# A change to a kernel

A Trainium2 kernel in raw Bass. Each change is traced through the code before it is run; then its result is given, and at the end why.

## The inputs

From the reference program:

~~~python
kernel_name = 'mk_recurrent_d1_jaxref_r4_25e84b'
~~~

The reference program's inputs, by name, type and shape:

~~~text
L0_attn_hidden_states: float32 [4, 512, 1024]
L0_attn_in_proj_w: float32 [10304, 1024]
L0_attn_conv_weight: float32 [6144, 4]
L0_attn_conv_bias: float32 [6144]
L0_attn_dt_bias: float32 [64]
L0_attn_A_log: float32 [64]
L0_attn_D: float32 [64]
L0_attn_norm_weight: float32 [4096]
L0_attn_out_proj_w: float32 [1024, 4096]
L0_ffn_W_res: float32 [16, 1024]
L0_ffn_W_pre: float32 [4, 1024]
L0_ffn_W_post: float32 [4, 1024]
L0_ffn_H_res_base: float32 [4, 4]
L0_ffn_H_pre_base: float32 [4]
L0_ffn_H_post_base: float32 [4]
L0_ffn_gate: float32 [1]
L0_ffn_W_branch: float32 [256, 256]
~~~

## The kernel

This version passes the check below. Parts that the changes do not touch are left out, as marked.

~~~python
from contextlib import ExitStack
import concourse.bass as bass
from concourse import mybir
F32 = mybir.dt.float32
F32R = mybir.dt.float32r
ALU = mybir.AluOpType
ACT = mybir.ActivationFunctionType
AX = mybir.AxisListType
P = 128
TOKENS, DM = 2048, 1024
SEQ = 512
HALF = 1024
HALVES = TOKENS // HALF
SEQS = HALF // SEQ
NT = HALF // P
CHUNKS = SEQ // P
KT = DM // P
HEADS, HD, GROUPS = 64, 64, 8
HPG = HEADS // GROUPS
GC = HPG * HD
XT = GC // P
INNER = HEADS * HD
CONV_TILES = XT + 2
TILES = CONV_TILES + XT
SLOTS = TILES * SEQS
CONV_SLOTS = CONV_TILES * SEQS
GATE_SLOTS = XT * SEQS
OT = INNER // P
STREAMS, CW = 4, 256
SMALL = HEADS + STREAMS * STREAMS + 2 * STREAMS
LN_EPS, NORM_EPS, RMS_EPS = 1e-5, 1e-5, 1.1920929e-07
TAU = 0.1
SINKHORN = 50
LOG_ZERO = -110.0
def need(eng, sem, value):
    if isinstance(value, int) and value <= 0:
        return
    eng.wait_ge(sem, value)
def chunk_tile(k):
    return CHUNKS * (k % SEQS) + k // SEQS
class Core:
    def __init__(self, nc, ctx, dram):
        self.nc, self.dram = nc, dram
        self.phase_sems = []
        def sb(name, shape, dt=F32):
            return ctx.enter_context(nc.sbuf_tensor(name, shape, dt))
        self.bank = [ctx.enter_context(nc.psum_tensor(f"bank{i}", [P, 512], F32)) for i in range(8)]
# ... lines 48 to 55 left out
    def semaphore(self, name):
        self.phase_sems.append(self.nc.alloc_semaphore(name=name))
        return self.phase_sems[-1]
    def end_phase(self):
        self.nc.all_engine_barrier()
        self.nc.clear_and_free_semaphores(self.phase_sems)
        self.phase_sems = []
        self.nc.all_engine_barrier()
def prefetch_x(sp, d, mix, half, loaded):
    for t in range(XT):
        sp.dma_start(mix.xbc[:, t, :], d["x"][half * NT + t]).then_inc(loaded, 16)
class Mixer:
    def __init__(self, nc, ctx):
        def sb(name, shape, dt=F32):
            return ctx.enter_context(nc.sbuf_tensor(name, shape, dt))
        self.conv_w = sb("conv_w", [P, GROUPS, CONV_TILES, 5])
        self.norm_w = sb("norm_w", [P, GROUPS, XT])
        self.d_all = sb("d_all", [P, HEADS])
        self.a_neg = sb("a_neg", [P, HEADS])
        self.x_hi = sb("x_hi", [P, KT, HALF], F32R)
        self.x_lo = sb("x_lo", [P, KT, HALF], F32R)
        self.xbc = sb("xbc", [P, CONV_TILES, HALF])
        self.dt = sb("dt", [P, NT, HEADS])
        self.cum = sb("cum", [P, NT, HEADS])
        self.exp_cum = sb("exp_cum", [P, NT, HEADS])
        self.decay = sb("decay", [P, NT, HEADS])
        self.exp_last = sb("exp_last", [P, NT, HEADS])
START = CONV_SLOTS
MULT = CONV_SLOTS + 1
TURN = SLOTS
DRAIN = 2
FILL = {2 * NT - 5: (0, 4), 2 * NT: (4, KT)}
EARLY_TURN = 4
def mixer_block(nc, core, mix, half):
    d = core.dram
    bank_proj = core.bank[0:2]
    bank_x, bank_bg, bank_y, bank_inter, bank_state, bank_turn = core.bank[2:8]
    with ExitStack() as ctx:
        def sb(name, shape, dt=F32):
            return ctx.enter_context(nc.sbuf_tensor(f"{name}_{half}", shape, dt))
        def sem(name):
            return core.semaphore(f"{name}_{half}")
# ... lines 98 to 105 left out
        cum_b = sb("cum_b", [P, 2, HPG, P])
        attn = sb("attn", [P, 2, HPG, P])
        bc = sb("bc", [P, P])
# ... lines 109 to 127 left out
        def flat(t):
            return t[:, :, :].rearrange("p a b -> p (a b)")
# ... lines 130 to 143 left out
        LG = SMALL - HEADS
# ... lines 145 to 158 left out
        summed, cum_copied, decay_step = sem("summed"), sem("cum_copied"), sem("decay_step")
        cum_turned, cum_hm_copied, cum_stored = sem("cum_turned"), sem("cum_hm_copied"), sem("cum_stored")
        lg_step, lg_exp = sem("lg_step"), sem("lg_exp")
        bx_done, mix_step, mix_turned, mix_copied = sem("bx_done"), sem("mix_step"), sem("mix_turned"), sem("mix_copied")
        branch_done, branch_copied = sem("branch_done"), sem("branch_copied")
        branch_stored = [sem("branch_stored0"), sem("branch_stored1")]
        w_loaded = [sem("w_loaded0"), sem("w_loaded1")]
        w_hi_done, w_split = sem("w_hi_done"), sem("w_split")
        proj_done, conv_taken, gate_taken = sem("proj_done"), sem("conv_taken"), sem("gate_taken")
        tap_done, conv_step, tanh_done, silu_done = sem("tap_done"), sem("conv_step"), sem("tanh_done"), sem("silu_done")
        gate_done = sem("gate_done")
        cum_loaded = [sem("cum_loaded0"), sem("cum_loaded1")]
        diff_done, exp_done, bc_done, dtx_done = sem("diff_done"), sem("exp_done"), sem("bc_done"), sem("dtx_done")
        dx_done, b_copied, dec_done, attn_done = sem("dx_done"), sem("b_copied"), sem("dec_done"), sem("attn_done")
        started, multiplied, y_turned = sem("started"), sem("multiplied"), sem("y_turned")
        inter_step, y_done, state_step, state_done = sem("inter_step"), sem("y_done"), sem("state_step"), sem("state_done")
        squared, nvar_done, rstd_done, yn_done = sem("squared"), sem("nvar_done"), sem("nrstd_done"), sem("yn_done")
        gated = sem("gated")
        inter_hi, inter_lo = sem("inter_hi"), sem("inter_lo")
        dec_high, dec_low = sem("dec_high"), sem("dec_low")
        stored = [sem("stored0"), sem("stored1")]
        x_ahead = sem("x_ahead")
# ... lines 181 to 185 left out
        MOVES = NT - SEQS
        def heads(ap):
            return ap.rearrange("p (h c) -> p h c", c=HD)
        def turn_bank(k, drain):
            return bank_proj[0] if drain and k % 2 else bank_turn
        def per_head(table, k, g):
            return table[:, chunk_tile(k), bass.ds(g * HPG, HPG)].unsqueeze(2).to_broadcast([P, HPG, HD])
        def groups(eng, step):
            step(0, True, False)
            step(1, False, False)
            with eng.Fori(2, GROUPS - 1) as g:
                step(g, False, False)
            step(GROUPS - 1, False, True)
        def tail_of(g, s, first):
            if first:
                return None, None, None
            return g - 1, (NT - 1 if s == MULT + NT - 1 - SLOTS else None), (s if s < NT else None)
        @block.sync
        def _(sp):
            def load_w(g, m):
                n = TILES * g + m
                need(sp, w_split, n - 1)
                sp.dma_start(w_raw[:, m % 2, :, :], d["w_in"][g, m]).then_inc(w_loaded[m % 2], 16)
            def store(g, k):
                sp.wait_ge(gated, NT * g + k + 1)
                t = chunk_tile(k)
                sp.dma_start(d["y"][half, bass.ds(g * XT, XT), :, t * P:(t + 1) * P].rearrange("k p i -> p k i"),
                             gate[:, :, t * P:(t + 1) * P]).then_inc(stored[k % 2], 16)
            def load_bx(t):
                if t >= 2:
                    sp.wait_ge(mix_step, 3 * (t - 1))
                else:
                    sp.wait_ge(small_copied, 2)
                sp.dma_start(bx[t % 2], d["x"][half * NT + t]).then_inc(bx_loaded[t % 2], 16)
            def step(g, first, last):
                for s in range(SLOTS):
                    if first and s < NT:
                        load_bx(s)
                    if not first and s < NT:
                        store(g - 1, s)
                    if s % 2 == 0:
                        ahead = s // 2 + 3
                        if ahead < TILES:
                            load_w(g, ahead)
                        elif not last:
                            load_w(g + 1, ahead - TILES)
            def load_x(t):
                sp.wait_ge(turned, 2 * (t - XT) + 2)
                sp.dma_start(xt[:, t % XT, :], d["x"][half * NT + t]).then_inc(x_loaded[t % XT], 16)
# ... lines 235 to 266 left out
            def decayed(g, k):
                pool.wait_ge(dtx_done, NT * g + k + 1)
                need(pool, dec_low, MOVES * g + k)
                pool.tensor_tensor(heads(dtx_dec[:, :]), heads(dtx[:, k % 2, :]),
                                   per_head(mix.decay, k, g), ALU.mult).then_inc(dec_done, 1)
            def decayed_low(g, k):
                pool.wait_ge(b_copied, MOVES * g + k + 1)
                pool.tensor_tensor(b_lo[:, :], b_tok[:, :], b_hi[:, :].bitcast(F32), ALU.subtract)
                pool.wait_ge(dec_high, MOVES * g + k + 1)
                pool.tensor_tensor(dec_lo[:, :], dtx_dec[:, :], dec_hi[:, :].bitcast(F32),
                                   ALU.subtract).then_inc(dec_low, 1)
            def inter_low(g, k):
                pool.wait_ge(inter_hi, (NT - SEQS) * g + k - SEQS + 1)
                toks = slice(chunk_tile(k) * P, (chunk_tile(k) + 1) * P)
                pool.tensor_tensor(c_lo[:, :], xbc[:, XT + 1, toks], c_hi[:, :].bitcast(F32), ALU.subtract)
                pool.tensor_tensor(st_lo[:, :], state[:, k % 2, :], st_hi[:, :].bitcast(F32),
                                   ALU.subtract).then_inc(inter_lo, 1)
            def norm(g, k):
                pool.wait_ge(squared, NT * g + k + 1)
                pool.tensor_tensor(var_eps[:, k % 2:k % 2 + 1], ssq[:, k % 2:k % 2 + 1], eps[:, :],
                                   ALU.add).then_inc(nvar_done, 1)
                pool.wait_ge(nvar_done, NT * g + k + 1)
                need(pool, yn_done, NT * g + k - 1)
                pool.tensor_tensor(rstd[:, k % 2:k % 2 + 1], var_eps[:, k % 2:k % 2 + 1], core.neg_half[:, 0:1],
                                   ALU.pow).then_inc(rstd_done, 1)
            def make_masks():
                pool.memset(core.ident[:, :], 0.0).then_inc(masks, 1)
                pool.memset(core.causal[:, :], 1.0).then_inc(masks, 1)
                pool.memset(core.neg_half[:, :], -0.5).then_inc(masks, 1)
                pool.wait_ge(masks, 3)
                pool.affine_select(out=core.ident[:, :], in_=core.ident[:, :], compare_op=ALU.not_equal,
                                   fill=1.0, base=0, pattern=[[-1, P]], channel_multiplier=1).then_inc(masks, 1)
                pool.affine_select(out=core.causal[:, :], in_=core.causal[:, :], compare_op=ALU.is_ge,
                                   fill=0.0, base=0, pattern=[[1, P]], channel_multiplier=-1).then_inc(masks, 1)
# ... lines 301 to 320 left out
            def mix_streams(t):
                pool.wait_ge(bx_done, t + 1)
                pool.wait_ge(lg_step, 9)
                need(pool, mix_turned, t - 1)
                streams = bx[t % 2].rearrange("p (s c) -> p s c", c=CW)
                weights = sm[:, t, 0, :].unsqueeze(2).to_broadcast([P, STREAMS, CW])
                pool.tensor_tensor(streams, streams, weights, ALU.mult).then_inc(mix_step, 1)
                pool.wait_ge(mix_step, 3 * t + 1)
                pool.tensor_tensor(bx[t % 2][:, 0:2 * CW], bx[t % 2][:, 0:2 * CW], bx[t % 2][:, 2 * CW:],
                                   ALU.add).then_inc(mix_step, 1)
                pool.wait_ge(mix_step, 3 * t + 2)
                pool.tensor_tensor(mixed[t % 2], bx[t % 2][:, 0:CW], bx[t % 2][:, CW:2 * CW], ALU.add).then_inc(mix_step, 1)
# ... lines 333 to 358 left out
        def _(act):
            def split_hi(g, m):
                n = TILES * g + m
                act.wait_ge(w_loaded[m % 2], 16 * ((TILES // 2) * g + m // 2 + 1))
                need(act, proj_done, SLOTS * g + 2 * (m - 1))
                act.activation(w_hi[m % 2][:, :, :], w_raw[:, m % 2, :, :], ACT.Copy).then_inc(w_hi_done, 1)
            def split_next_hi(g, s, last):
                if s % 2 == 0:
                    m = s // 2 + 1
                    if m < TILES:
                        split_hi(g, m)
                    elif not last:
                        split_hi(g + 1, 0)
            def tap(g, s):
                act.wait_ge(proj_done, SLOTS * g + s + 1)
                need(act, silu_done, CONV_SLOTS * g + s - 1)
                act.wait_ge(tap_ready, g + 1)
                m = s // 2
                act.activation(acc[:, s % 2, :], bank_proj[s % 2][:, :], ACT.Identity,
                               bias=tap_par[:, m, 1:2], scale=tap_par[:, m, 0:1]).then_inc(tap_done, 1)
            def tap_params(g):
                act.activation(tap_par[:, :, :], mix.conv_w[:, g, :, 3:5], ACT.Copy).then_inc(tap_ready, 1)
            def tanh(g, s):
                act.wait_ge(conv_taken, CONV_SLOTS * g + s + 1)
                act.activation(th[:, s % 2, :], acc[:, s % 2, :], ACT.Tanh).then_inc(tanh_done, 1)
            def gate_in(g, s):
# ... lines 385 to 389 left out
                else:
                    act.wait_ge(gate_done, GATE_SLOTS * g + v - 1)
                if v == 0:
                    for i in range(2):
                        need(act, stored[i], 16 * (NT // 2) * g)
                act.activation(th[:, s % 2, :], bank_proj[s % 2][:, :], ACT.Tanh, scale=0.5).then_inc(tanh_done, 1)
                act.activation(gate[:, t, q * SEQ:(q + 1) * SEQ], bank_proj[s % 2][:, :], ACT.Identity,
                               scale=mix.norm_w[:, g, t:t + 1]).then_inc(gate_taken, 1)
            def load_cum(g, k):
                need(act, diff_done, NT * g + k - 1)
                act.dma_start(cum_b[:, k % 2, :, :],
                              d["cum"][half, chunk_tile(k), bass.ds(g * HPG, HPG), :].partition_broadcast(P)
                              ).then_inc(cum_loaded[k % 2], 16)
            def exps(g, k):
                act.wait_ge(diff_done, NT * g + k + 1)
                act.activation(attn[:, k % 2, :, :], attn[:, k % 2, :, :], ACT.Exp).then_inc(exp_done, 1)
            def b_tokens(g, k):
                act.wait_ge(bc_done, NT * g + k + 1)
                need(act, multiplied, NT * g + k)
                need(act, dec_low, MOVES * g + k)
                act.activation(b_tok[:, :], bank_bg[:, 0:P], ACT.Copy)
                act.activation(b_hi[:, :], bank_bg[:, 0:P], ACT.Copy).then_inc(b_copied, 1)
            def decayed_high(g, k):
                act.wait_ge(dec_done, MOVES * g + k + 1)
                need(act, multiplied, NT * g + k)
                act.activation(dec_hi[:, :], dtx_dec[:, :], ACT.Copy).then_inc(dec_high, 1)
            def square(g, k):
                act.wait_ge(y_done, NT * g + k + 1)
                need(act, y_turned, NT * (g - 1) + k + 1)
                act.activation(yn[:, k, :], y[:, :], ACT.Square, scale=GC ** -0.5,
                               accum_out=ssq[:, k % 2:k % 2 + 1]).then_inc(squared, 1)
            def inter_high(g, k):
                act.wait_ge(multiplied, NT * g + k)
                act.wait_ge(state_done, MOVES * g + k - SEQS + 1)
                toks = slice(chunk_tile(k) * P, (chunk_tile(k) + 1) * P)
                act.activation(c_hi[:, :], xbc[:, XT + 1, toks], ACT.Copy)
                act.activation(st_hi[:, :], state[:, k % 2, :], ACT.Copy).then_inc(inter_hi, 1)
            def scale_y(g, k):
                act.wait_ge(rstd_done, NT * g + k + 1)
                act.activation(yn[:, k, :], y[:, :], ACT.Copy, scale=rstd[:, k % 2:k % 2 + 1]).then_inc(yn_done, 1)
            def high(n):
                t, h = divmod(n, 2)
                act.wait_ge(turned, n + 1)
                act.activation(mix.x_hi[:, 4 * h:4 * h + 4, t * P:(t + 1) * P],
                               core.bank[2 + n % 4][:, :].rearrange("p (k c) -> p k c", c=P), ACT.Copy).then_inc(hi_done, 1)
            def by_token(bank):
                return bank[:, :].rearrange("p (t h) -> p t h", h=HEADS)
            def early(s):
                if s == 2:
                    act.wait_ge(lg_step, 6)
                    act.activation(sm, sm, ACT.Exp).then_inc(lg_exp, 1)
                    act.wait_ge(z_done, 2)
                    act.activation(soft, z, ACT.Abs).then_inc(soft_step, 1)
                    act.wait_ge(soft_step, 1)
                    act.activation(soft, soft, ACT.Exp, scale=-1.0).then_inc(soft_step, 1)
                    act.wait_ge(soft_step, 2)
                    act.activation(soft, soft, ACT.Ln, bias=1.0).then_inc(soft_step, 1)
                if s == 5:
                    act.wait_ge(summed, 2)
                    act.activation(mix.cum[:, :, :], by_token(bank_y), ACT.Copy).then_inc(cum_copied, 1)
                    act.activation(mix.exp_cum[:, :, :], by_token(bank_y), ACT.Exp)
                    act.activation(mix.exp_last[:, :, :], by_token(bank_inter), ACT.Exp).then_inc(cum_copied, 1)
                if s == 7:
                    act.wait_ge(decay_step, 1)
                    act.activation(mix.decay[:, :, :], mix.decay[:, :, :], ACT.Exp).then_inc(decay_step, 1)
                    act.wait_ge(cum_turned, 2)
                    for i in range(2):
                        act.activation(cum_hm[:, i * 512:(i + 1) * 512], core.bank[6 + i][0:HEADS, :],
                                       ACT.Copy).then_inc(cum_hm_copied, 1)
                    act.wait_ge(cum_hm_copied, 2)
                    act.dma_start(d["cum"][half].rearrange("t h i -> h t i"),
                                  cum_hm.rearrange("h (t i) -> h t i", i=P)).then_inc(cum_stored, 16)
                t = s - EARLY_TURN - 1
                if 0 <= t < NT:
                    act.wait_ge(branch_done, t + 1)
                    if t >= 2:
                        act.wait_ge(branch_stored[t % 2], 16 * (t // 2))
                    act.activation(branch[t % 2], bank_bg[:, 0:CW], ACT.Copy).then_inc(branch_copied, 1)
                    act.wait_ge(branch_copied, t + 1)
                    act.dma_start(d["branch"][half, :, t, :], branch[t % 2]).then_inc(branch_stored[t % 2], 16)
                t = s - EARLY_TURN
                if 0 <= t < NT:
                    act.wait_ge(mix_turned, t + 1)
                    need(act, branch_done, t - 1)
                    act.activation(mixed_t[t % 2], bank_x[:, 0:CW], ACT.Copy).then_inc(mix_copied, 1)
            def step(g, first, last):
                for s in range(SLOTS):
# ... lines 477 to 491 left out
                    if mult is not None:
                        square(before, mult)
                        scale_y(before, mult)
                    if s in ((10, 11) if first else (4, 5)):
                        if first:
                            act.wait_ge(cum_stored, 16)
                        load_cum(g, s % 2)
                    if START <= s:
                        k = s - START
                        exps(g, k)
                        split_next_hi(g, s, last)
                        if k < NT - 2:
                            load_cum(g, k + 2)
                        if k >= SEQS:
                            inter_high(g, k)
                        if k:
                            square(g, k - 1)
                        if k < MOVES:
                            b_tokens(g, k)
                        if k:
# ... lines 512 to 514 left out
            for t in range(NT):
                high(2 * t)
                high(2 * t + 1)
                if t == 3 and first_half:
                    act.wait_ge(params_loaded, 80)
                    act.activation(mix.a_neg[:, :], mix.a_neg[:, :], ACT.Exp).then_inc(a_exp, 1)
                if t == 0:
                    act.wait_ge(small_loaded, 16)
                    act.activation(small_hi, small_raw, ACT.Copy).then_inc(small_step, 1)
                if t == 3:
                    split_hi(0, 0)
# ... lines 526 to 528 left out
            for q in range(SEQS):
                act.wait_ge(small_done, SEQS * (q + 1))
                act.activation(small[:, q * SEQ:(q + 1) * SEQ], core.bank[6 + q][0:SMALL, :], ACT.Copy).then_inc(small_copied, 1)
            groups(act, step)
            square(GROUPS - 1, NT - 1)
            scale_y(GROUPS - 1, NT - 1)
        @block.vector
        def _(dve):
            def split_lo(g, m):
                dve.wait_ge(w_hi_done, TILES * g + m + 1)
                need(dve, proj_done, SLOTS * g + 2 * (m - 1))
                dve.tensor_tensor(w_lo[m % 2][:, :, :], w_raw[:, m % 2, :, :], w_hi[m % 2][:, :, :].bitcast(F32),
                                  ALU.subtract).then_inc(w_split, 1)
            def split_next_lo(g, s, last):
                if s % 2 == 0:
                    m = s // 2 + 1
                    if m < TILES:
                        split_lo(g, m)
                    elif not last:
                        split_lo(g + 1, 0)
            def conv(g, s):
                m = s // 2
                dve.wait_ge(tap_done, CONV_SLOTS * g + s + 1)
                for back in (1, 2, 3):
                    if back > 1:
                        dve.wait_ge(conv_step, 2 * (CONV_SLOTS * g + s) + back - 1)
                    dve.scalar_tensor_tensor(acc[:, s % 2, back:], bank_proj[s % 2][:, 0:SEQ - back],
                                             mix.conv_w[:, g, m, 3 - back:4 - back], acc[:, s % 2, back:],
                                             ALU.mult, ALU.add).then_inc(conv_taken if back == 3 else conv_step, 1)
            def silu(g, s):
                m, q = divmod(s, SEQS)
                dve.wait_ge(tanh_done, SLOTS * g + s + 1)
                if s == 0:
                    need(dve, started, NT * g)
                if m == CONV_TILES - 1:
                    need(dve, multiplied, NT * g)
                dve.scalar_tensor_tensor(xbc[:, m, q * SEQ:(q + 1) * SEQ], th[:, s % 2, :], 1.0, acc[:, s % 2, :],
                                         ALU.add, ALU.mult).then_inc(silu_done, 1)
            def gate_silu(g, s):
                v = s - CONV_SLOTS
                t, q = divmod(v, SEQS)
                dve.wait_ge(gate_taken, GATE_SLOTS * g + v + 1)
                dve.scalar_tensor_tensor(gate[:, t, q * SEQ:(q + 1) * SEQ], th[:, s % 2, :], 1.0,
                                         gate[:, t, q * SEQ:(q + 1) * SEQ], ALU.add, ALU.mult).then_inc(gate_done, 1)
            def diffs(g, k):
                dve.wait_ge(cum_loaded[k % 2], 16 * ((NT // 2) * g + k // 2 + 1))
                need(dve, multiplied, NT * g + k - 1)
                for h in range(HPG):
                    op = dve.tensor_scalar(attn[:, k % 2, h, :], cum_b[:, k % 2, h, :],
                                           mix.cum[:, chunk_tile(k), bass.ds(g * HPG + h, 1)], 0.0,
                                           ALU.subtract, ALU.min)
                op.then_inc(diff_done, 1)
            def after_start(g, k):
                dve.wait_ge(started, NT * g + k + 1)
                dve.tensor_tensor(bc[:, :], bank_bg[:, P:2 * P], core.causal[:, :], ALU.mult).then_inc(bc_done, 1)
                need(dve, multiplied, NT * g + k - 1)
                dve.tensor_tensor(heads(dtx[:, k % 2, :]), heads(bank_x[:, :]), per_head(mix.dt, k, g),
                                  ALU.mult).then_inc(dtx_done, 1)
                dve.wait_ge(exp_done, NT * g + k + 1)
                dve.wait_ge(bc_done, NT * g + k + 1)
                dve.tensor_tensor(attn[:, k % 2, :, :], attn[:, k % 2, :, :],
                                  bc[:, :].unsqueeze(1).to_broadcast([P, HPG, P]), ALU.mult).then_inc(attn_done, 1)
                dve.tensor_tensor(heads(dx[:, :]), heads(bank_x[:, :]),
                                  mix.d_all[:, bass.ds(g * HPG, HPG)].unsqueeze(2).to_broadcast([P, HPG, HD]),
                                  ALU.mult).then_inc(dx_done, 1)
            def after_mult(g, k):
                dve.wait_ge(multiplied, NT * g + k + 1)
                need(dve, yn_done, NT * g + k)
                yk = y[:, :]
                if k < SEQS:
                    dve.wait_ge(dx_done, NT * g + k + 1)
                    dve.tensor_tensor(yk, bank_y[:, :], dx[:, :], ALU.add).then_inc(y_done, 1)
                    dve.tensor_copy(state[:, k % 2, :], bank_state[:, :]).then_inc(state_done, 1)
                    return
                at = 2 * (MOVES * g + k - SEQS)
                dve.tensor_tensor(heads(yk), heads(bank_inter[:, :]), per_head(mix.exp_cum, k, g),
                                  ALU.mult).then_inc(inter_step, 1)
                if k < MOVES:
                    dve.wait_ge(state_done, MOVES * g + k - SEQS + 1)
                    dve.tensor_tensor(heads(state[:, k % 2, :]), heads(state[:, k % 2, :]), per_head(mix.exp_last, k, g),
                                      ALU.mult).then_inc(state_step, 1)
                dve.wait_ge(inter_step, at + 1)
                dve.tensor_tensor(yk, yk, bank_y[:, :], ALU.add).then_inc(inter_step, 1)
                if k < MOVES:
                    dve.wait_ge(state_step, (MOVES - SEQS) * g + k - SEQS + 1)
                    dve.tensor_tensor(state[:, k % 2, :], state[:, k % 2, :], bank_state[:, :],
                                      ALU.add).then_inc(state_done, 1)
                dve.wait_ge(inter_step, at + 2)
                dve.wait_ge(dx_done, NT * g + k + 1)
                dve.tensor_tensor(yk, yk, dx[:, :], ALU.add).then_inc(y_done, 1)
            def gate_y(g, k, drain=False):
                t = chunk_tile(k)
                dve.wait_ge(y_turned, NT * g + k + 1)
                dve.wait_ge(gate_done, GATE_SLOTS * (g + 1))
                gate_k = gate[:, :, t * P:(t + 1) * P]
                dve.tensor_tensor(gate_k, turn_bank(k, drain)[:, :].rearrange("p (k i) -> p k i", i=P), gate_k,
                                  ALU.mult).then_inc(gated, 1)
            def low(n):
                t, h = divmod(n, 2)
                dve.wait_ge(hi_done, n + 1)
                dve.tensor_tensor(mix.x_lo[:, 4 * h:4 * h + 4, t * P:(t + 1) * P],
                                  core.bank[2 + n % 4][:, :].rearrange("p (k c) -> p k c", c=P),
                                  mix.x_hi[:, 4 * h:4 * h + 4, t * P:(t + 1) * P].bitcast(F32),
                                  ALU.subtract).then_inc(lo_done, 1)
            def front():
                for t in range(NT):
# ... lines 635 to 663 left out
            def over_tiles(row, n):
                return row.unsqueeze(1).to_broadcast([P, NT // 2, n])
            def early(s):
                if s == 1:
                    dve.wait_ge(rows_loaded, 32)
                    for i, b in enumerate((bank_x, bank_bg)):
                        part = b[:, 0:4 * SMALL].rearrange("p (t c) -> p t c", c=SMALL)
                        tiles = slice(4 * i, 4 * i + 4)
                        dve.wait_ge(to_tokens, i + 1)
                        dve.tensor_tensor(z[:, tiles, :], part[:, :, 0:HEADS], over_tiles(dt_bias, HEADS),
                                          ALU.add).then_inc(z_done, 1)
                        if i == 0:
                            dve.wait_ge(rms_step, 4)
                        dve.tensor_tensor(logits[:, tiles, :], part[:, :, HEADS:],
                                          rms[:, tiles].unsqueeze(2).to_broadcast([P, NT // 2, LG]),
                                          ALU.mult).then_inc(lg_step, 1)
                    dve.wait_ge(lg_step, 2)
                    dve.tensor_tensor(logits, logits, base.unsqueeze(1).to_broadcast([P, NT, LG]),
                                      ALU.add).then_inc(lg_step, 1)
                    dve.wait_ge(lg_step, 3)
                    two = logits[:, :, STREAMS * STREAMS:].rearrange("p t (w s) -> p t w s", s=STREAMS)
                    dve.tensor_copy(core.res_logits[:, half * NT:(half + 1) * NT, :], logits[:, :, 0:STREAMS * STREAMS])
                    dve.tensor_reduce(sm_max, two, AX.X, ALU.max).then_inc(lg_step, 1)
                    dve.wait_ge(lg_step, 4)
                    dve.tensor_tensor(sm, two, sm_max.unsqueeze(3).to_broadcast([P, NT, 2, STREAMS]),
                                      ALU.subtract).then_inc(lg_step, 2)
                if s == 2:
                    dve.wait_ge(z_done, 2)
                    dve.tensor_scalar(mix.dt[:, :, :], z, 0.0, None, ALU.max).then_inc(dt_step, 1)
                    dve.wait_ge(lg_exp, 1)
                    dve.tensor_reduce(sm_sum, sm, AX.X, ALU.add).then_inc(lg_step, 1)
                    dve.wait_ge(lg_step, 7)
                    dve.reciprocal(sm_sum, sm_sum).then_inc(lg_step, 1)
                    dve.wait_ge(lg_step, 8)
                    dve.tensor_tensor(sm, sm, sm_sum.unsqueeze(3).to_broadcast([P, NT, 2, STREAMS]),
                                      ALU.mult).then_inc(lg_step, 1)
                    dve.wait_ge(lg_step, 9)
                    dve.tensor_copy(core.h_post[:, half * NT:(half + 1) * NT, :], sm[:, :, 1, :])
                if s == 3:
                    dve.wait_ge(dt_step, 1)
                    dve.wait_ge(soft_step, 3)
                    dve.tensor_tensor(mix.dt[:, :, :], mix.dt[:, :, :], soft, ALU.add).then_inc(dt_step, 1)
                    dve.wait_ge(dt_step, 2)
                    dve.tensor_tensor(decays, mix.dt[:, :, :], mix.a_neg[:, :].unsqueeze(1).to_broadcast([P, NT, HEADS]),
                                      ALU.mult).then_inc(dt_step, 1)
                    dve.wait_ge(dt_step, 3)
                    dve.tensor_scalar(decays, decays, LOG_ZERO, None, ALU.max).then_inc(dt_step, 1)
                if s == 6:
                    dve.wait_ge(cum_copied, 2)
                    dve.tensor_tensor(mix.decay[:, :, :], bank_inter[:, :].rearrange("p (t h) -> p t h", h=HEADS),
                                      mix.cum[:, :, :], ALU.subtract).then_inc(decay_step, 1)
                t = s - 2
                if 0 <= t < NT:
                    dve.wait_ge(bx_loaded[t % 2], 16 * (t // 2 + 1))
                    dve.tensor_scalar(bx[t % 2], bx[t % 2], mv[:, t, 0:1],
                                      core.rstd[:, half * NT + t:half * NT + t + 1],
                                      ALU.subtract, ALU.mult).then_inc(bx_done, 1)
                if s == START:
                    for i in range(2):
                        dve.wait_ge(branch_stored[i], 16 * NT // 2)
            def step(g, first, last):
                for s in range(SLOTS):
                    before, mult, turn = tail_of(g, s, first)
                    if s < START:
                        split_next_lo(g, s, last)
                    elif s > START:
                        diffs(g, s - START)
                    if first:
                        early(s)
                    if s < CONV_SLOTS:
                        conv(g, s)
                        if s:
                            silu(g, s - 1)
                    else:
                        if s == CONV_SLOTS:
                            silu(g, s - 1)
                            diffs(g, 0)
                        gate_silu(g, s)
                    if mult is not None:
                        after_mult(before, mult)
                    if turn is not None:
                        gate_y(before, turn)
                    if START <= s:
                        k = s - START
                        if k:
                            after_mult(g, k - 1)
# ... lines 750 to 758 left out
        def _(pe):
            def project(g, s, part=(0, KT)):
# ... lines 761 to 775 left out
                if part[1] == KT:
                    mm.then_inc(proj_done, 1)
            def start(g, k):
                t = chunk_tile(k)
                toks = slice(t * P, (t + 1) * P)
                pe.wait_ge(silu_done, CONV_SLOTS * (g + 1))
                need(pe, dx_done, NT * g + k)
                need(pe, bc_done, NT * g + k)
                need(pe, b_copied, MOVES * g + min(k, MOVES))
                for c in range(XT):
                    pe.transpose(bank_x[:, c * P:(c + 1) * P], xbc[:, c, toks], core.ident[:, :])
                pe.transpose(bank_bg[:, 0:P], xbc[:, XT, toks], core.ident[:, :])
                pe.matmul(bank_bg[:, P:2 * P], xbc[:, XT, toks], xbc[:, XT + 1, toks],
                          start=True, stop=True).then_inc(started, 1)
            def mult(g, k):
                t = chunk_tile(k)
                pe.wait_ge(attn_done, NT * g + k + 1)
                pe.wait_ge(dtx_done, NT * g + k + 1)
                need(pe, y_done, NT * g + k)
                need(pe, state_done, MOVES * g + min(k, MOVES))
# ... lines 796 to 809 left out
            def turn(g, k, drain=False):
                pe.wait_ge(yn_done, NT * g + k + 1)
                if drain:
                    pe.wait_ge(gate_taken, GATE_SLOTS * GROUPS)
                    need(pe, gated, NT * g + k - 1)
                else:
                    need(pe, gated, NT * g + k)
                for c in range(XT):
                    mm = pe.transpose(turn_bank(k, drain)[:, c * P:(c + 1) * P], yn[:, k, c * P:(c + 1) * P], core.ident[:, :])
                mm.then_inc(y_turned, 1)
            def front():
                pair = 2 * P
                def small_products(n):
                    pe.wait_ge(lo_done, 4 * n + 4)
                    pe.wait_ge(small_step, 2)
                    toks = slice(n * pair, (n + 1) * pair)
                    out = core.bank[6 + n // 2][0:SMALL, (n % 2) * pair:(n % 2 + 1) * pair]
                    for k in range(KT):
                        pe.matmul(out, small_hi[:, k, :], mix.x_hi[:, k, toks], start=(k == 0), stop=False)
                        pe.matmul(out, small_hi[:, k, :], mix.x_lo[:, k, toks], start=False, stop=False)
                        mm = pe.matmul(out, small_lo[:, k, :], mix.x_hi[:, k, toks], start=False, stop=(k == KT - 1))
                    mm.then_inc(small_done, 1)
                if first_half:
                    pe.wait_ge(masks, 5)
                for n in range(2 * NT):
# ... lines 835 to 837 left out
                    for k in range(4):
                        mm = pe.transpose(core.bank[2 + n % 4][:, k * P:(k + 1) * P],
                                          xt[:, t % XT, (4 * h + k) * P:(4 * h + k + 1) * P], core.ident[:, :])
                    mm.then_inc(turned, 1)
                    if n % 4 == 1 and n > 4:
                        small_products(n // 4 - 1)
# ... lines 844 to 847 left out
            def small_to_tokens():
                pe.wait_ge(small_copied, 2)
                for i, b in enumerate((bank_x, bank_bg)):
                    for t in range(4 * i, 4 * i + 4):
                        mm = pe.transpose(b[:, (t % 4) * SMALL:(t % 4 + 1) * SMALL],
                                          small[:, t * P:(t + 1) * P], core.ident[0:SMALL, 0:SMALL])
                    mm.then_inc(to_tokens, 1)
            def early(s):
                if s == 4:
                    pe.wait_ge(dt_step, 4)
                    pe.wait_ge(constants, 2)
                    pe.matmul(bank_y[:, :], core.causal[:, :], decays.rearrange("p t h -> p (t h)"),
                              start=True, stop=True).then_inc(summed, 1)
                    pe.matmul(bank_inter[:, :], ones, decays.rearrange("p t h -> p (t h)"),
                              start=True, stop=True).then_inc(summed, 1)
                if s == 6:
                    pe.wait_ge(cum_copied, 2)
                    for i in range(2):
                        for t in range(4 * i, 4 * i + 4):
                            mm = pe.transpose(core.bank[6 + i][0:HEADS, (t % 4) * P:(t % 4 + 1) * P], mix.cum[:, t, :],
                                              core.ident[:, :])
                        mm.then_inc(cum_turned, 1)
                t = s - EARLY_TURN
                if 0 <= t < NT:
                    if t == 0:
                        pe.wait_ge(branch_w_loaded, 16)
                    pe.wait_ge(mix_copied, t + 1)
                    need(pe, branch_copied, t)
                    for c in range(2):
                        mm = pe.matmul(bank_bg[:, 0:CW], mixed_t[t % 2][:, c * P:(c + 1) * P],
                                       w_branch[:, c, :], start=(c == 0), stop=(c == 1))
                    mm.then_inc(branch_done, 1)
            def turn_mixed(t):
                pe.wait_ge(mix_step, 3 * (t + 1))
                pe.wait_ge(lg_step, 2)
                need(pe, mix_copied, t)
                for c in range(2):
                    mm = pe.transpose(bank_x[:, c * P:(c + 1) * P], mixed[t % 2][:, c * P:(c + 1) * P], core.ident[:, :])
                mm.then_inc(mix_turned, 1)
            def step(g, first, last):
                for s in range(SLOTS):
                    before, mult_k, turn_k = tail_of(g, s, first)
# ... lines 890 to 917 left out
def output_block(nc, core):
    d = core.dram
    bank = core.bank
    NS = STREAMS
    PASSES = 2 * HALVES
    ROWS = 2 * NT
    with ExitStack() as ctx:
        def sb(name, shape, dt=F32):
            return ctx.enter_context(nc.sbuf_tensor(name, shape, dt))
        def sem(name):
            return core.semaphore(name)
# ... lines 929 to 962 left out
        TURNS = OT // 2 - 2
        SK_TURNS = (TURNS, (SINKHORN - 1) // 2 - TURNS)
        SK_AHEAD = SINKHORN - 1 - 2 * sum(SK_TURNS)
# ... lines 966 to 984 left out
        F_PARTS = ((0, 6), (6, 14), (14, NS * NS), (0, 0))
        def tile_steps(eng, p, one, part):
            def turn(i, last):
                for q in range(4):
                    if not (last and q == 3):
                        one(p, 2 * i + (q + 1) // 2, (q + 1) % 2)
                    elif p + 1 < PASSES:
                        one(p + 1, 0, 0)
                    part((p - 2) * NT + i, i, p, q, last)
            with eng.Fori(0, NT - 1) as i:
                turn(i, False)
            turn(NT - 1, True)
        @block.sync
        def _(sp):
            def load(p, i, j):
                need(sp, k_split, OT * p + 2 * i + j - 1)
                sp.dma_start(y_raw[:, j, :], d["y"][p // 2, 2 * i + j]).then_inc(k_loaded[j], 16)
                sp.dma_start(w_raw[:, j, :], d["w_out"][p % 2, 2 * i + j]).then_inc(k_loaded[j], 16)
            for p in range(2):
                k_steps(sp, p, load)
            def load_tile(n, i, p, part):
                if part < 2:
                    half = slice(part * 512, (part + 1) * 512)
                    sp.dma_start(xq[:, half], d["x"][n][:, half]).then_inc(tile_loaded, 16)
                else:
                    sp.dma_start(br[:, :], d["branch"][p - 2, :, i, :]).then_inc(tile_loaded, 16)
            def tile(n, i, p, q, last):
                if q and not (last and p == PASSES - 1):
                    sp.wait_ge(tile_xn, n + 1)
                    sp.wait_ge(post_done, NS * n + NS)
                    load_tile(n + 1, 0 if last else i + 1, p + 1 if last else p, q - 1)
# ... lines 1016 to 1046 left out
            def split_hi(p, i, j):
                kk = OT * p + 2 * i + j
                act.wait_ge(k_loaded[j], 32 * ((OT // 2) * p + i + 1))
                need(act, k_done, kk - 1)
                act.activation(y_hi[j][:, :], y_raw[:, j, :], ACT.Copy)
                act.activation(w_hi[j][:, :], w_raw[:, j, :], ACT.Copy).then_inc(k_hi, 1)
            def evacuate(p):
                act.wait_ge(k_done, OT * (p + 1))
                if p == 2:
                    act.wait_ge(s_mul, NT)
                for t in range(0, NT, 2):
                    act.activation(s_sb[:, t, (p % 2) * 512:(p % 2 + 1) * 512], bank[t][:, :],
                                   ACT.Copy).then_inc(evacuated[0], 1)
# ... lines 1060 to 1074 left out
            def guarded():
                act.wait_ge(guard_step, 3)
                act.activation(mat_e[:, :, :, :], mat[:, :, :, :], ACT.Exp).then_inc(guard_act, 1)
                act.wait_ge(guard_step, 4)
                act.activation(tot[:, :, :], tot[:, :, :], ACT.Ln).then_inc(guard_act, 1)
                act.wait_ge(guard_step, 7)
                act.activation(mat[:, :, :, :], mat[:, :, :, :], ACT.Exp).then_inc(guard_act, 1)
# ... lines 1082 to 1094 left out
            def split_lo(p, i, j):
                kk = OT * p + 2 * i + j
                dve.wait_ge(k_hi, kk + 1)
                need(dve, k_done, kk - 1)
                dve.tensor_tensor(y_lo[j][:, :], y_raw[:, j, :], y_hi[j][:, :].bitcast(F32), ALU.subtract)
                dve.tensor_tensor(w_lo[j][:, :], w_raw[:, j, :], w_hi[j][:, :].bitcast(F32), ALU.subtract).then_inc(k_split, 1)
            def over_rows(a):
                return a.unsqueeze(3).to_broadcast([P, ROWS, NS, NS])
            def over_columns(a):
                return a.unsqueeze(2).to_broadcast([P, ROWS, NS, NS])
# ... lines 1105 to 1125 left out
            def iterate(n):
                for side, view, over in ((0, by_row, over_rows), (1, by_column, over_columns)):
                    at = 3 * (2 * n + side)
                    if not (isinstance(at, int) and at == 0):
                        dve.wait_ge(sk_step, at)
                    dve.tensor_reduce(tot[:, :, :], view, AX.X, ALU.add).then_inc(sk_step, 1)
                    dve.wait_ge(sk_step, at + 1)
                    dve.reciprocal(tot[:, :, :], tot[:, :, :]).then_inc(sk_step, 1)
                    dve.wait_ge(sk_step, at + 2)
                    dve.tensor_tensor(by_row, by_row, over(tot[:, :, :]), ALU.mult).then_inc(sk_step, 1)
            def extra(p, i, j):
                iterate(SK_AHEAD + 2 * (p * SK_TURNS[0]) + 2 * i + j)
            def evacuate(p):
                dve.wait_ge(k_done, OT * (p + 1))
                if p == 2:
                    dve.wait_ge(s_mul, NT)
                for t in range(1, NT, 2):
                    dve.tensor_copy(s_sb[:, t, (p % 2) * 512:(p % 2 + 1) * 512], bank[t][:, :]).then_inc(evacuated[1], 1)
# ... lines 1144 to 1208 left out
            def products(p, i, j, first=False, last=False):
                pe.wait_ge(k_split, OT * p + 2 * i + j + 1)
                for t in range(NT):
                    if first and p:
                        pe.wait_ge(evacuated[t % 2], NT // 2 * (p - 1) + t // 2 + 1)
                    toks = slice(t * P, (t + 1) * P)
                    pe.matmul(bank[t][:, :], y_hi[j][:, toks], w_hi[j][:, :], start=first, stop=False)
                    pe.matmul(bank[t][:, :], y_hi[j][:, toks], w_lo[j][:, :], start=False, stop=False)
                    mm = pe.matmul(bank[t][:, :], y_lo[j][:, toks], w_hi[j][:, :], start=False, stop=last)
                mm.then_inc(k_done, 1)
# ... lines 1219 to 1226 left out
def program(nc, x, w_in, w_small, conv_w, norm_w, D, dt_bias, A_log, base, w_branch, gate, w_out, out):
    def scratch(name, shape):
        return nc.dram_tensor(name, shape, F32, kind="Internal").ap()
# ... lines 1230 to 1234 left out
        core = Core(nc, ctx, dram)
# ... lines 1236 to 1241 left out
def kernel(**inputs):
# ... lines 1243 to 1248 left out
    def tiles(w):
        n = w.shape[0] // (GROUPS * P)
        return w.reshape(GROUPS, n, P, KT, P).transpose(0, 1, 4, 3, 2)
    w_in = _np.concatenate([tiles(wi[INNER:2 * INNER]), tiles(wi[2 * INNER:2 * INNER + gn]),
                            tiles(wi[2 * INNER + gn:2 * INNER + 2 * gn]), tiles(wi[0:INNER])], axis=1)
    def channels(v):
        rest = v.shape[1:]
        parts = [v[0:INNER].reshape(GROUPS, XT, P, *rest), v[INNER:INNER + gn].reshape(GROUPS, 1, P, *rest),
                 v[INNER + gn:].reshape(GROUPS, 1, P, *rest)]
        return _np.moveaxis(_np.concatenate(parts, axis=1), 2, 0)
# ... lines 1259 to 1275 left out
    args = {n: nc.dram_tensor(f"in_{n}", v.shape, mybir.dt.from_np(v.dtype), kind="ExternalInput").ap()
            for n, v in arrays.items()}
    args["out"] = nc.dram_tensor("out", (2 * NT, P, DM), F32, kind="ExternalOutput").ap()
# ... lines 1279 to 1282 left out
~~~

## The check

Each version is built for the chip and then run in the instruction-level simulator with its race detector on. The run must end, and the outputs must be finite and agree with the reference within bounds. A version can fail by a data race, a semaphore race, a deadlock, NaN or inf, wrong values, a read of memory that it has not written, or a refusal by the build. The simulator fills memory that was never written with NaN and refuses most reads of bytes that still belong to an earlier tile. The race detector takes semaphore waits and drains, with what follows from them, as order. Queue order serves between TensorE's matmuls and transposes, except in the row-tile case below; on another engine it does not order a compute instruction's write after an earlier compute instruction's read, whatever the distance. It also counts as data races, when nothing orders them, two engines on one PSUM bank and 32-partition quadrant, reads included; two matmuls from different row tiles of one tiling mode into one bank and quadrant; and two Pool instructions in which different Q7 cores both read or both write the same 16 partitions, the cores being counted from each operand's start partition. A wait on an engine's compute instruction covers its earlier compute instructions. Most reads of SBUF or PSUM bytes last written under another tensor's name are refused, padding included.

## Change 1, to the kernel above

~~~diff
--- before.py
+++ after.py
@@ -76,7 +76,7 @@
         self.x_lo = sb("x_lo", [P, KT, HALF], F32R)
         self.xbc = sb("xbc", [P, CONV_TILES, HALF])
         self.dt = sb("dt", [P, NT, HEADS])
-        self.cum = sb("cum", [P, NT, HEADS])
+        self.neg_cum = sb("neg_cum", [P, NT, HEADS])
         self.exp_cum = sb("exp_cum", [P, NT, HEADS])
         self.decay = sb("decay", [P, NT, HEADS])
         self.exp_last = sb("exp_last", [P, NT, HEADS])
@@ -168,7 +168,7 @@
         tap_done, conv_step, tanh_done, silu_done = sem("tap_done"), sem("conv_step"), sem("tanh_done"), sem("silu_done")
         gate_done = sem("gate_done")
         cum_loaded = [sem("cum_loaded0"), sem("cum_loaded1")]
-        diff_done, exp_done, bc_done, dtx_done = sem("diff_done"), sem("exp_done"), sem("bc_done"), sem("dtx_done")
+        exp_done, bc_done, dtx_done = sem("exp_done"), sem("bc_done"), sem("dtx_done")
         dx_done, b_copied, dec_done, attn_done = sem("dx_done"), sem("b_copied"), sem("dec_done"), sem("attn_done")
         started, multiplied, y_turned = sem("started"), sem("multiplied"), sem("y_turned")
         inter_step, y_done, state_step, state_done = sem("inter_step"), sem("y_done"), sem("state_step"), sem("state_done")
@@ -396,13 +396,17 @@
                 act.activation(gate[:, t, q * SEQ:(q + 1) * SEQ], bank_proj[s % 2][:, :], ACT.Identity,
                                scale=mix.norm_w[:, g, t:t + 1]).then_inc(gate_taken, 1)
             def load_cum(g, k):
-                need(act, diff_done, NT * g + k - 1)
+                need(act, exp_done, NT * g + k - 1)
                 act.dma_start(cum_b[:, k % 2, :, :],
                               d["cum"][half, chunk_tile(k), bass.ds(g * HPG, HPG), :].partition_broadcast(P)
                               ).then_inc(cum_loaded[k % 2], 16)
             def exps(g, k):
-                act.wait_ge(diff_done, NT * g + k + 1)
-                act.activation(attn[:, k % 2, :, :], attn[:, k % 2, :, :], ACT.Exp).then_inc(exp_done, 1)
+                act.wait_ge(cum_loaded[k % 2], 16 * ((NT // 2) * g + k // 2 + 1))
+                need(act, multiplied, NT * g + k - 1)
+                for h in range(HPG):
+                    op = act.activation(attn[:, k % 2, h, :], cum_b[:, k % 2, h, :], ACT.Exp,
+                                        bias=mix.neg_cum[:, chunk_tile(k), bass.ds(g * HPG + h, 1)])
+                op.then_inc(exp_done, 1)
             def b_tokens(g, k):
                 act.wait_ge(bc_done, NT * g + k + 1)
                 need(act, multiplied, NT * g + k)
@@ -446,7 +450,7 @@
                     act.activation(soft, soft, ACT.Ln, bias=1.0).then_inc(soft_step, 1)
                 if s == 5:
                     act.wait_ge(summed, 2)
-                    act.activation(mix.cum[:, :, :], by_token(bank_y), ACT.Copy).then_inc(cum_copied, 1)
+                    act.activation(mix.neg_cum[:, :, :], by_token(bank_y), ACT.Copy, scale=-1.0).then_inc(cum_copied, 1)
                     act.activation(mix.exp_cum[:, :, :], by_token(bank_y), ACT.Exp)
                     act.activation(mix.exp_last[:, :, :], by_token(bank_inter), ACT.Exp).then_inc(cum_copied, 1)
                 if s == 7:
@@ -455,7 +459,7 @@
                     act.wait_ge(cum_turned, 2)
                     for i in range(2):
                         act.activation(cum_hm[:, i * 512:(i + 1) * 512], core.bank[6 + i][0:HEADS, :],
-                                       ACT.Copy).then_inc(cum_hm_copied, 1)
+                                       ACT.Copy, scale=-1.0).then_inc(cum_hm_copied, 1)
                     act.wait_ge(cum_hm_copied, 2)
                     act.dma_start(d["cum"][half].rearrange("t h i -> h t i"),
                                   cum_hm.rearrange("h (t i) -> h t i", i=P)).then_inc(cum_stored, 16)
@@ -570,14 +574,6 @@
                 dve.wait_ge(gate_taken, GATE_SLOTS * g + v + 1)
                 dve.scalar_tensor_tensor(gate[:, t, q * SEQ:(q + 1) * SEQ], th[:, s % 2, :], 1.0,
                                          gate[:, t, q * SEQ:(q + 1) * SEQ], ALU.add, ALU.mult).then_inc(gate_done, 1)
-            def diffs(g, k):
-                dve.wait_ge(cum_loaded[k % 2], 16 * ((NT // 2) * g + k // 2 + 1))
-                need(dve, multiplied, NT * g + k - 1)
-                for h in range(HPG):
-                    op = dve.tensor_scalar(attn[:, k % 2, h, :], cum_b[:, k % 2, h, :],
-                                           mix.cum[:, chunk_tile(k), bass.ds(g * HPG + h, 1)], 0.0,
-                                           ALU.subtract, ALU.min)
-                op.then_inc(diff_done, 1)
             def after_start(g, k):
                 dve.wait_ge(started, NT * g + k + 1)
                 dve.tensor_tensor(bc[:, :], bank_bg[:, P:2 * P], core.causal[:, :], ALU.mult).then_inc(bc_done, 1)
@@ -586,8 +582,9 @@
                                   ALU.mult).then_inc(dtx_done, 1)
                 dve.wait_ge(exp_done, NT * g + k + 1)
                 dve.wait_ge(bc_done, NT * g + k + 1)
-                dve.tensor_tensor(attn[:, k % 2, :, :], attn[:, k % 2, :, :],
-                                  bc[:, :].unsqueeze(1).to_broadcast([P, HPG, P]), ALU.mult).then_inc(attn_done, 1)
+                dve.scalar_tensor_tensor(attn[:, k % 2, :, :], attn[:, k % 2, :, :], 1.0,
+                                         bc[:, :].unsqueeze(1).to_broadcast([P, HPG, P]),
+                                         ALU.min, ALU.mult).then_inc(attn_done, 1)
                 dve.tensor_tensor(heads(dx[:, :]), heads(bank_x[:, :]),
                                   mix.d_all[:, bass.ds(g * HPG, HPG)].unsqueeze(2).to_broadcast([P, HPG, HD]),
                                   ALU.mult).then_inc(dx_done, 1)
@@ -711,7 +708,7 @@
                 if s == 6:
                     dve.wait_ge(cum_copied, 2)
                     dve.tensor_tensor(mix.decay[:, :, :], bank_inter[:, :].rearrange("p (t h) -> p t h", h=HEADS),
-                                      mix.cum[:, :, :], ALU.subtract).then_inc(decay_step, 1)
+                                      mix.neg_cum[:, :, :], ALU.add).then_inc(decay_step, 1)
                 t = s - 2
                 if 0 <= t < NT:
                     dve.wait_ge(bx_loaded[t % 2], 16 * (t // 2 + 1))
@@ -726,8 +723,6 @@
                     before, mult, turn = tail_of(g, s, first)
                     if s < START:
                         split_next_lo(g, s, last)
-                    elif s > START:
-                        diffs(g, s - START)
                     if first:
                         early(s)
                     if s < CONV_SLOTS:
@@ -737,7 +732,6 @@
                     else:
                         if s == CONV_SLOTS:
                             silu(g, s - 1)
-                            diffs(g, 0)
                         gate_silu(g, s)
                     if mult is not None:
                         after_mult(before, mult)
@@ -864,7 +858,7 @@
                     pe.wait_ge(cum_copied, 2)
                     for i in range(2):
                         for t in range(4 * i, 4 * i + 4):
-                            mm = pe.transpose(core.bank[6 + i][0:HEADS, (t % 4) * P:(t % 4 + 1) * P], mix.cum[:, t, :],
+                            mm = pe.transpose(core.bank[6 + i][0:HEADS, (t % 4) * P:(t % 4 + 1) * P], mix.neg_cum[:, t, :],
                                               core.ident[:, :])
                         mm.then_inc(cum_turned, 1)
                 t = s - EARLY_TURN
~~~

### Trace

1. Hunks in order.
- Mixer buffer `cum` becomes `neg_cum`, same shape [128, 8, 64].
- Semaphore `diff_done` goes.
- `load_cum` now needs `exp_done`. `exps` waits on `cum_loaded` and `multiplied`, and issues 8 ScalarE Exp with a per-partition bias, from `cum_b` into `attn`.
- The s == 5 copy gets scale -1, and so does the `cum_hm` copy at s == 7.
- VectorE `diffs` is removed.
- `after_start` multiplies through `scalar_tensor_tensor` with min 1.0.
- Decay becomes an add with `neg_cum`.
- Both `diffs` calls go.
- The PE transposes `neg_cum`.

2. Constants: XT = 4, CONV_TILES = 6, TILES = 10, SLOTS = 20, CONV_SLOTS = START = 12, MULT = 13, NT = 8, SEQS = 2, CHUNKS = 4, MOVES = 6, HPG = 8.

3. Signs. `neg_cum` holds -cum. The PE transposes -cum and `cum_hm` applies scale -1, so DRAM `cum` holds +cum as before. The exponent is cum_b + (-cum), which equals the former difference. Decay is total + (-cum), also unchanged. The algebra agrees.

4. Does ScalarE read `neg_cum` as bias before its own write lands? It is written at s = 5 with `.then_inc(cum_copied, 1)`. At s = 6 the PE runs `pe.wait_ge(cum_copied, 2)` and then increments `cum_turned`. At s = 7 ScalarE runs `act.wait_ge(cum_turned, 2)`. The first `exps` is at s = 12, so the write is ordered and fresh.

5. `cum_b` slots. Loads 0 and 1 of group 0 are issued at s = 10 and 11, after `cum_stored` reaches 16. `exps(0,0)` waits `cum_loaded[0]` at 16; k = 1 waits `cum_loaded[1]` at 16; k = 2 waits `cum_loaded[0]` at 32; k = 7 waits `cum_loaded[1]` at 64. Load k+2 follows `exps(g, k)` and needs `exp_done` at 8g + k + 1, whose increment sits on the eighth Exp of tile k. Thus the slot has been read, and each parity semaphore has one DMA in flight. For g = 1 the load at s = 4 needs 7 and the one at s = 5 needs 8, both supplied by group 0. No semaphore race here.

6. `attn` slots. `exps(g,k)` overwrites `attn[k % 2]`, last used by the product of tile k-2. `need(act, multiplied, NT * g + k - 1)` covers that product. The product itself waits `attn_done`, so the VectorE access of tile k-2 is covered too. For g = 1, k = 0, the value is 7, the first seven products of group 0. For k = 7 it is 14, tiles through k = 5 of group 1.

7. Can this hang? ScalarE at slot 12 + k awaits the product of k-2. The same slot already awaits product k-1 in `inter_high`, with `multiplied` at 8g + k. Product k needs `attn_done`, which needs `exp_done` k. `exps(k)` precedes those later waits and no longer depends on VectorE's tile-k work, so the chain has lost edges rather than gained a cycle. The bodies of PE `step` and `mult` are partly left out; the printed waits form no cycle.

8. Which orders went with `diffs`? ScalarE used to learn of earlier VectorE work through `diff_done`.
- `b_tokens` has `bc_done` of tile k, so its `bank_bg` read follows VectorE's.
- `square` has `y_done`.
- `inter_high` has `state_done` and `multiplied`.
- `split_hi` has `proj_done`, with the PE side in `project` left out.

On VectorE, does writing `bc` for tile k overtake the read of tile k-1? `started` follows the PE's `need(pe, dx_done, NT * g + k)`, and `dx` comes after that read. For the `dx` write, the wait on this tile's `bc_done` covers earlier VectorE instructions, including a `dx` read issued before it. These stay ordered.

9. Operands. `mix.neg_cum[:, chunk_tile(k), bass.ds(g * HPG + h, 1)]` is [128, 1] in SBUF. The ScalarE page of the Trainium skill allows a per-partition pointer bias. A register-held index is already used for the scale `mix.norm_w[:, g, t:t + 1]`. The min/mult operands match at [128, 8, 128], and only SBUF is read. The new decay add has one PSUM input, `bank_inter`, beside SBUF. No illegal operand shows.

10. Range of the Exp. Before, `ALU.subtract, ALU.min` with 0.0 bounded the argument at 0 before Exp. Now Exp sees the raw difference, and min 1.0 comes afterwards on VectorE. `attn` is computed for all 128 x 128 pairs, including columns i below partition p, which causal later zeroes. There cum_b[i] - cum[p] is minus the sum of decays i+1 to p: positive for negative decays. For p = 127, i = 0 it sums 127 steps.

11. How large can it get? `decays` is `mix.dt` times `mix.a_neg`, clamped below at LOG_ZERO = -110 per step. One step may therefore contribute 110, already past about 88.7 where fp32 exp overflows. Over 127 steps an average decay of only -0.7 suffices: 0.7 x 127 = 88.9. `dt` is a softplus, about 0.69 at a zero argument, so a unit rate is near the limit and larger rates pass it. The drawn A_log and dt_bias are not printed, so the actual maximum cannot be formed; many heads at modest rates would overflow.

12. Does the inf vanish? min(inf, 1.0) = 1.0, then times the masked `bc` of 0 gives 0, so no NaN follows and the final output would remain finite and right. On causal pairs the difference is at most rounding above zero, and min 1.0 matches the old bound. Yet `attn` itself holds inf between the ScalarE write and the VectorE read, and an infinity on the way counts against a version.

13. Weighing. Ordering, signs, slots and operand shapes close. What remains is the unbounded Exp on the masked triangle, met first at `exps(0, 0)` if rates are of ordinary size. The forecast is an inf on the way. The doubt is whether the drawn rates reach 88.7, and whether a masked intermediate infinity is caught.

Verdict before the run: it produces NaN or inf (chance of passing: 42 in 100).

### Result

The version produced NaN or inf.

~~~text
NonfiniteError: dt.float32@cum_b_0_set:[[2048, 128], [1, 128]]_acted has 2288 nonfinite elements, 13.96484375%
~~~

## Trying a fix

Steps 10 and 11 found it: the reported `cum_b_0` activation holds 2288 of 128 x 128 elements nonfinite, 13.96 percent. A repair must bound the argument before Exp, on ScalarE. Abs, then Exp with scale -1.0, does so and keeps `neg_cum`.

~~~diff
--- before.py
+++ after.py
@@ -169,5 +169,5 @@
         gate_done = sem("gate_done")
         cum_loaded = [sem("cum_loaded0"), sem("cum_loaded1")]
-        exp_done, bc_done, dtx_done = sem("exp_done"), sem("bc_done"), sem("dtx_done")
+        diff_done, exp_done, bc_done, dtx_done = sem("diff_done"), sem("exp_done"), sem("bc_done"), sem("dtx_done")
         dx_done, b_copied, dec_done, attn_done = sem("dx_done"), sem("b_copied"), sem("dec_done"), sem("attn_done")
         started, multiplied, y_turned = sem("started"), sem("multiplied"), sem("y_turned")
@@ -405,7 +405,9 @@
                 need(act, multiplied, NT * g + k - 1)
                 for h in range(HPG):
-                    op = act.activation(attn[:, k % 2, h, :], cum_b[:, k % 2, h, :], ACT.Exp,
+                    op = act.activation(attn[:, k % 2, h, :], cum_b[:, k % 2, h, :], ACT.Abs,
                                         bias=mix.neg_cum[:, chunk_tile(k), bass.ds(g * HPG + h, 1)])
-                op.then_inc(exp_done, 1)
+                op.then_inc(diff_done, 1)
+                act.wait_ge(diff_done, NT * g + k + 1)
+                act.activation(attn[:, k % 2, :, :], attn[:, k % 2, :, :], ACT.Exp, scale=-1.0).then_inc(exp_done, 1)
             def b_tokens(g, k):
                 act.wait_ge(bc_done, NT * g + k + 1)
~~~

Causal differences are at most rounding above zero, so minus their absolute value preserves them; masked ones now give at most 1 and are then zeroed. The wait on `diff_done` orders the eight Abs writes before Exp, counting once per tile, and the restored semaphore fitted before. Risks are an ordering fault behind left-out lines, which the early stop could have hidden, and rounding of near-zero differences. Both look small. Chance of passing: 88 in 100.

The patched version passed the check.

The run confirms that the bounded argument ends the overflow and that the whole kernel passes; it was not run on a chip. The patch cures the fault, at the price of a second ScalarE pass over `attn`. "must bound the argument before Exp, on ScalarE" is too strong: a VectorE bound would do, but takes back the move. "preserves them" holds only up to rounding: a difference r just above zero becomes -r, where the old clamp gave 0. `ALU.min` with 1.0 is now redundant, and `load_cum` could wait on `diff_done`.

## Why change 1 failed

The rule is the check's own: no NaN or inf on the way, in elements that a mask later zeroes too. In the passing kernel `ALU.subtract, ALU.min` with 0.0 bounded the argument before ScalarE read it.

On a chip the code's min would give 1.0 and the masked zero would remove it, so by this arithmetic likely only the checker objects (not run).

The trace in hindsight. The forecast was right. Steps 10 to 12 decided it, and their numbers recount.

Step 7 is incomplete: it says the slot awaits product k-1 "in `inter_high`", which runs only for k >= 2; for k = 0 and 1 `b_tokens` has that wait.

Step 11 rested on rates not printed, and step 7 partly on the left-out `step` and `mult`. The first result settles both doubts of step 13: the drawn rates do overflow, and the simulator refuses this infinity at the ScalarE activation that writes it, masked or not. The patched version's pass leaves no ordering fault that the early stop had hidden from the check.

To carry over. When a clamp moves from an exponential's argument to its result, bound the argument over every element computed, masked ones included, since this check refuses an infinity that a ScalarE activation such as Exp writes where it is first written.
